# A change to a kernel

A Trainium2 kernel in raw Bass. Each change is traced through the code before it is run; then its result is given, and at the end why.

## The inputs

From the reference program:

~~~python
kernel_name = 'mk_adaln_d1_jaxref_r8_c58ec4'
~~~

The reference program's inputs, by name, type and shape:

~~~text
L0_attn_x: float32 [8, 512, 128]
L0_attn_wq: float32 [1024, 128]
L0_attn_wk: float32 [1024, 128]
L0_attn_wv: float32 [1024, 128]
L0_attn_wo: float32 [128, 1024]
L0_ffn_g_shared: float32 [128]
L0_ffn_W1_s: float32 [2, 128, 512]
L0_ffn_b1_s: float32 [2, 512]
L0_ffn_W2_s: float32 [2, 512, 128]
L0_ffn_b2_s: float32 [2, 128]
L0_ffn_g_routed: float32 [128]
L0_ffn_W1_r: float32 [8, 128, 512]
L0_ffn_b1_r: float32 [8, 512]
L0_ffn_W2_r: float32 [8, 512, 128]
L0_ffn_b2_r: float32 [8, 128]
L0_ffn_centroids: float32 [128, 8]
L0_c: float32 [8, 128]
L0_wmod: float32 [128, 768]
~~~

## The kernel

This version passes the check below. Parts that the changes do not touch are left out, as marked.

~~~python
from contextlib import ExitStack
import concourse.bass as bass
# ... lines 3 to 9 stand in the diff
ds = bass.ds
P = 128
BATCH, SEQ, C = 8, 512, 128
HEADS, DH = 16, 64
CHUNKS = HEADS
GT = SEQ // HEADS
NPOS = GT * CHUNKS
QUADS = BATCH * SEQ // P
GQ = P // GT
# ... lines 19 to 27 stand in the diff
EPS_LN = 1e-5
EPS_RMS = float(2.0 ** -23)
# ... lines 30 to 41 stand in the diff
    def __init__(self, eng, n):
        self.eng, self.n = eng, n
    def __call__(self, sem, per, count):
        if isinstance(self.n, int):
            if self.n * per + count > 0:
                self.eng.wait_ge(sem, self.n * per + count)
        else:
            self.eng.wait_ge(sem, self.n * per + count)
def chain(eng, sem):
    seen = [0]
    def link(ins):
        seen[0] += 1
        ins.then_inc(sem, 1)
        eng.wait_ge(sem, seen[0])
    return link
def prepare(nc, t, dram):
# ... lines 58 to 64 stand in the diff
            sem, ("modB_copied", "var_ready", "std_ready", "z_ready", "zT_done", "hT_ready"))
        dchain, achain, pchain = sem("dve_chain_a"), sem("act_chain_a"), sem("pool_chain_a")
        cT, sc, ec = sb("cT", [P, BATCH]), sb("sc", [P, BATCH]), sb("ec", [P, BATCH])
# ... lines 68 to 74 stand in the diff
        block = ctx.enter_context(nc.Block())
        @block.sync
        def _(sp):
            sp.dma_start(cT[:], dram["cT"]).then_inc(loaded_c, 16)
            sp.dma_start(wmod[:], dram["wmod"]).then_inc(loaded_c, 16)
# ... lines 80 to 85 stand in the diff
        def _(pool):
            link = chain(pool, pchain)
            link(pool.memset(t["ident"][:], 0.0))
# ... lines 89 to 94 stand in the diff
            act.activation(ec[:], cT[:], ACT.Exp, scale=NEG).then_inc(exp_c, 1)
            for b in range(BATCH):
                act.wait_ge(modB_done, b + 1)
                act.activation(t["modB"][:, :, b, :], pmod[:, b % 2, :].rearrange("p (k c) -> p k c", c=C),
                               ACT.Copy).then_inc(modB_copied, 1)
            act.wait_ge(var_ready, 1)
            act.activation(t["rstd"][:], t["var"][:], ACT.Sqrt).then_inc(std_ready, 1)
# ... lines 102 to 122 left out
        def _(dve):
# ... lines 124 to 132 left out
            dve.tensor_scalar(t["var"][:], t["var"][:], EPS_LN, None, ALU.add).then_inc(var_ready, 1)
# ... lines 134 to 138 left out
            for b in range(BATCH + 1):
                if b < BATCH:
                    if b >= 2:
                        dve.wait_ge(zT_done, b - 1)
                    for q in range(QB):
                        k = b * QB + q
                        ins = dve.tensor_scalar(z[:, b % 2, q, :], t["x"][:, k, :], t["mean"][:, k:k + 1],
                                                t["rstd"][:, k:k + 1], ALU.subtract, ALU.mult)
                    ins.then_inc(z_ready, 1)
                if b >= 1:
                    dve.wait_ge(zT_done, b)
                    dve.tensor_scalar(t["hT"][:, (b - 1) * QB:b * QB, :].rearrange("p q c -> p (q c)"),
                                      pT[:, (b - 1) % 2, :], t["caT"][:, b - 1:b], t["saT"][:, b - 1:b],
# ... lines 152 to 166 stand in the diff
        ins = dve.bn_stats(st[:, q, :], t["x"][:, q, :])
    link(ins)
    me, m2e, mo, m2o = (st[:, :, k] for k in (1, 2, 4, 5))
    link(dve.tensor_tensor(t["mean"][:], me, mo, ALU.add))
    link(dve.tensor_tensor(t["var"][:], me, mo, ALU.subtract))
    link(dve.tensor_scalar(t["mean"][:], t["mean"][:], 0.5, None, ALU.mult))
    link(dve.scalar_tensor_tensor(out=t["var"][:], in0=t["var"][:], scalar=C / 4.0, in1=t["var"][:],
                                  op0=ALU.mult, op1=ALU.mult))
# ... lines 175 to 186 stand in the diff
        s_done, max_done, exp_done, rden_done, p_scaled, t_done, t_out = map(
            sem, ("s_done", "max_done", "exp_done", "rden_done", "p_scaled", "t_done", "t_out"))
        pool_turn = sem("pool_turn")
        hq = sb("hq", [P, 2, P])
        Q = sb("Q", [P, 2, GQ, NPOS], F32R)
        KH = sb("KH", [P, 2, GQ, NPOS], F32R)
        KL = sb("KL", [P, 2, GQ, NPOS], F32R)
        V = sb("V", [P, 2, GQ, IT, DH])
        prob = sb("prob", [P, RING_P, NPOS])
# ... lines 196 to 201 stand in the diff
        hT, ident = t["hT"], t["ident"]
# ... lines 203 to 219 stand in the diff
                                   start=True, stop=True)
                mm.then_inc(qk_done, 1)
# ... lines 222 to 228 stand in the diff
                                   hq[:, nxt, slot * GT:(slot + 1) * GT], wv[:, c], start=True, stop=True,
                                   tile_position=(0, c * GT))
                mm.then_inc(v_done, 1)
        def pe_tile(pe, n, k):
            cnt, kq = Count(pe, n), k % KQ
            if within(n, KN, k):
# ... lines 235 to 241 stand in the diff
                                   part[:, par, slot, :], start=(part is KH), stop=(part is KL))
                mm.then_inc(s_done, 1)
                project(pe, n, k)
            kt = k - T_LAG
            if within(n, KN, kt):
                cnt(p_scaled, KN, kt + 1)
                cnt(t_out, KN, kt - RING_T + 1)
                for a in range(IT):
                    mm = pe.transpose(ps_t[:, kt % RING_T, a * P:(a + 1) * P],
                                      prob[:, kt % RING_P, a * P:(a + 1) * P], ident[:])
                mm.then_inc(t_done, 1)
            p, j = (k - PV_LAG) // 8, (k - PV_LAG) % 8
            if within(n, PN, p):
                half, a = j // IT, j % IT
                cols = slice(half * 256, half * 256 + 256)
                if a == 0:
# ... lines 258 to 263 stand in the diff
                    g = 2 * p + m
                    mm = pe.matmul(ps_o[HALF[m], p % 2, cols], V[:, (g // GQ) % 2, g % GQ, a, :],
                                   PT[:, g % GQ, a, cols], start=(j == 0), stop=(a == IT - 1),
                                   tile_position=(0, m * DH), skip_group_check=True)
# ... lines 268 to 274 stand in the diff
                    cnt(v_ready, GN, GQ * (qt + (3 if within(n, KN, k) else 2)))
                y_part = Y_AT.index(kq)
                for c in range(4 * y_part, 4 * y_part + 4):
                    mm = pe.matmul(ps_y, O[:, c, :], t["wo"][:, c * C:(c + 1) * C], start=(c == 0),
# ... lines 279 to 284 stand in the diff
            v = buf[rows, par, :, :].rearrange("p g (c o t) -> p o c g t", o=2, t=GT)
            return v[:, odd, 4 * half:4 * half + 4]
        def o_half(m, p, odd):
            slot = (2 * p + m) % GQ
            return (O[HALF[odd], :, slot * GT:(slot + 1) * GT],
                    ps_o[HALF[m], p % 2, :].rearrange("p (c o t) -> p o c t", o=2, t=GT)[:, odd])
        def before_o(cnt, p, odd):
# ... lines 292 to 298 stand in the diff
                if (k - odd) % KQ in QK_AT:
# ... lines 300 to 306 stand in the diff
            if within(n, KN, k):
                cnt(max_done, KN, k + 1)
                cnt(t_done, KN, k - RING_P + 1)
                r = k % RING_P
                act.activation(prob[:, r, :], ps_s[:, k % RING_S, :], ACT.Exp, bias=nmax[:, r:r + 1],
                               accum_out=den[:, r:r + 1]).then_inc(exp_done, 1)
                act_project(act, n, k)
            kt = k - T_LAG
            if within(n, KN, kt):
# ... lines 316 to 319 left out
                act.activation(PT[:, gt % GQ, :, it * P:(it + 1) * P],
                               ps_t[:, kt % RING_T, :].rearrange("p (a q) -> p a q", a=IT),
                               ACT.Copy).then_inc(t_out, 1)
            p, odd = (k - PV_LAG) // 8 - 1, (k - PV_LAG) % 8
            if odd < 2 and within(n, PN, p):
# ... lines 325 to 342 stand in the diff
                                      into_groups(hi, HALF[0], par, half, odd), ALU.subtract).then_inc(part_lo, 1)
            if kq in V_AT:
# ... lines 345 to 351 stand in the diff
            r = k % RING_P
            if within(n, KN, k):
# ... lines 354 to 356 left out
            p, odd = (k - PV_LAG) // 8 - 1, (k - PV_LAG) % 8
            if odd < 2 and within(n, PN, p):
                before_o(cnt, p, odd)
                o, sums = o_half(0, p, odd)
                dve.tensor_copy(o, sums).then_inc(o_dve, 1)
            if within(n, KN, k):
# ... lines 363 to 369 stand in the diff
            pool.tensor_scalar(prob[:, r, :], prob[:, r, :], rden[:, r:r + 1], 1.0, ALU.mult,
                               ALU.mult).then_inc(p_scaled, 1)
# ... lines 372 to 381 stand in the diff
                    cols = slice(8 * half * GT, 8 * (half + 1) * GT)
                    sp.dma_start(buf[HALF[1], nxt, :, cols].bitcast(F32),
                                 buf[HALF[0], nxt, :, cols].bitcast(F32)).then_inc(k_copied, 16)
# ... lines 385 to 388 left out
                for k in range(KN):
                    tile(eng, n, k)
# ... lines 391 to 584 stand in the diff
    sp.dma_start(raw[:, 0:HID], w1[i]).then_inc(t["w_loaded"][e % RING_W], 16)
    sp.dma_start(raw[:, HID:].rearrange("p (h c) -> p h c", h=HT), w2[i].rearrange("(h p) c -> p h c", p=P)
                 ).then_inc(t["w_loaded"][e % RING_W], 16)
def mix(nc, t, dram):
    with ExitStack() as ctx:
        sem = lambda name: ctx.enter_context(nc.semaphore(name))
        sb = lambda name, shape, dt=F32: ctx.enter_context(nc.sbuf_tensor(name, shape, dt))
        h_done, g_ready, g_hi, g_lo, w2_done = map(sem, ("h_done", "g_ready", "g_hi", "g_lo", "w2_done"))
        y_gated, acc_done, gate_done, gate_out = sem("y_gated"), sem("acc_done"), sem("gate_done"), sem("gate_out")
        gq_ready, gT_done, gT_hi, gT_lo, back_done, res_ready, stored = map(
            sem, ("gq_ready", "gT_done", "gT_hi", "gT_lo", "back_done", "res_ready", "stored"))
        w_scaled, w_hi, w_lo, sel_ready = sem("w_scaled"), sem("w_hi"), sem("w_lo"), sem("sel_ready")
        GH, GL = sb("GH", [P, RING_G, 512], F32R), sb("GL", [P, RING_G, 512], F32R)
        res = sb("res", [P, QB, C])
        gq = sb("gq", [P, QB, E_R])
# ... lines 600 to 607 stand in the diff
        units = [(e, h) for e in range(E) for h in range(HT)]
        U = len(units)
        SUMS = 1 + E_R
        sum_of = lambda e: max(0, e - E_S + 1)
        end_of = lambda s: (E_S + s) * HT - 1
        def within(n, per, index):
            return not isinstance(n, int) or 0 <= n * per + index < BATCH * per
# ... lines 615 to 722 left out
                    ins = dve.tensor_scalar(out, y, t["b2T"][:, 0:1], t["b2T"][:, 1:2], ALU.add, ALU.add)
                else:
                    cnt(gate_out, E_R, s - (0 if si > 0 else E_R))
                    ins = dve.scalar_tensor_tensor(out=out, in0=y, scalar=t["b2T"][:, E_S + s - 1:E_S + s],
                                                   in1=out, op0=ALU.add, op1=ALU.mult)
# ... lines 728 to 741 left out
                    pool.tensor_copy(gq[:], t["gate"][:, ds((n + 1) * QB, QB), :]).then_inc(gq_ready, 1)
# ... lines 743 to 749 left out
        block = ctx.enter_context(nc.Block())
        @block.gpsimd
        def _(pool):
            for e in range(E):
                pool.wait_ge(t["w_loaded"][e % RING_W], 32 * (e // RING_W + 1))
                k = 0 if e < E_S else 1
                pool.tensor_scalar(raw_of(e)[0], raw_of(e)[0], t["g2"][:, k:k + 1], 1.0, ALU.mult,
                                   ALU.mult).then_inc(w_scaled, 1)
                if e == 0:
                    pool.tensor_copy(gq[:], t["gate"][:, 0:QB, :]).then_inc(gq_ready, 1)
            pool_block(pool, 0)
            with pool.Fori(1, BATCH) as n:
                pool_block(pool, n)
        @block.tensor
        def _(pe):
            for u in range(U):
                pe_unit(pe, 0, u)
            with pe.Fori(1, BATCH) as n:
                for u in range(U):
                    pe_unit(pe, n, u)
            for u in range(BACK + 1):
                pe_unit(pe, BATCH, u)
        @block.scalar
        def _(act):
            act_weights(act, 0)
            for u in range(U):
                if u % HT == 1 and u // HT + 1 < E:
                    act_weights(act, u // HT + 1)
                act_unit(act, 0, u)
            with act.Fori(1, BATCH) as n:
                for u in range(U):
                    act_unit(act, n, u)
# ... lines 782 to 784 left out
            dve.tensor_scalar(gT[:].rearrange("p (q c) -> p q c", q=QB), t["ident"][:].unsqueeze(1).to_broadcast([P, QB, P]),
                              0.0, None, ALU.mult).then_inc(sel_ready, 1)
            dve.tensor_tensor(sel[:], t["ident"][:, 0:E_R].unsqueeze(2).to_broadcast([P, E_R, P]),
                              t["ident"][:, LOW:LOW + E_R].unsqueeze(2).to_broadcast([P, E_R, P]),
                              ALU.add).then_inc(sel_ready, 1)
# ... lines 790 to 799 left out
        def _(sp):
            for e in range(RING_W, E):
                sp.wait_ge(w_lo, 2 * (e - RING_W + 1))
                load_expert(sp, t, dram, e)
            out = dram["out"].rearrange("(b q p) c -> b p q c", q=QB, p=P)
            with sp.Fori(0, BATCH) as b:
                sp.wait_ge(res_ready, b * 2 + 2)
                sp.dma_start(out[ds(b, 1)].rearrange("b p q c -> (b p) q c"), res[:]).then_inc(stored, 16)
            sp.wait_ge(stored, 16 * BATCH)
def program(nc, dram):
    with ExitStack() as ctx:
        t = {}
        def keep(name, shape, dt=F32):
            t[name] = ctx.enter_context(nc.sbuf_tensor("t_" + name, shape, dt))
# ... lines 814 to 817 left out
        for name in ("mean", "var", "rstd"):
            keep(name, [P, QUADS])
# ... lines 820 to 842 stand in the diff
           L0_ffn_centroids, L0_c, L0_wmod):
    import numpy as np
# ... lines 845 to 859 left out
    dram = {k[:-5]: nc.dram_tensor(k, v.shape, F32, kind="ExternalInput").ap() for k, v in arrays.items()}
# ... lines 861 to 864 left out
~~~

## The check

Each version is built for the chip and then run in the instruction-level simulator with its race detector on. The run must end, and the outputs must be finite and agree with the reference within bounds. A version can fail by a data race, a semaphore race, a deadlock, NaN or inf, wrong values, a read of memory that it has not written, or a refusal by the build. The simulator fills memory that was never written with NaN and refuses most reads of bytes that still belong to an earlier tile.

## Change 1, to the kernel above

~~~diff
--- before.py
+++ after.py
@@ -3,7 +3,6 @@
 from concourse import mybir
 F32 = mybir.dt.float32
 F32R = mybir.dt.float32r
-BF16 = mybir.dt.bfloat16
 ACT = mybir.ActivationFunctionType
 ALU = mybir.AluOpType
 AX = mybir.AxisListType
@@ -19,9 +18,9 @@
 QB = SEQ // P
 IT = NPOS // P
 KQ = GQ * IT
-PAIR = 2
-KN = PAIR * KQ
-GN = PAIR * GQ
+SQ = QB
+KN = SQ * KQ
+GN = SQ * GQ
 E_S, E_R, HID = 2, 8, 512
 E = E_S + E_R
 HT = HID // P
@@ -30,12 +29,16 @@
 NEG = -1.0
 TOPK = 2
 RING_S, RING_T, RING_P = 2, 2, 4
-STEPS = QUADS // PAIR
+STEPS = QUADS // SQ
+TAIL_DVE = ("y_gated", "x_new", "stats", "mean_var", "var_eps", "rstd_a", "rstd_b", "rstd", "z", "z_scaled", "u",
+            "mean_square", "inv_rms_a", "inv_rms_b", "inv_rms", "un", "un_low", "one_plus", "score", "total",
+            "higher", "same", "inv_total", "same_lower", "before", "rank", "chosen", "gate")
+TAIL_ACT = ("ln_var", "rstd_0", "squares", "ln_square", "inv_rms_0", "un_high", "uT", "exp_logit")
 T_LAG = 3
 QK_AT, V_AT = (0, 4, 8, 12), (2, 5, 9, 11)
 Y_AT = (13, 15)
 PV_LAG = 10
-FN, PN = 4 * PAIR, GN // 2
+FN, PN = 4 * SQ, GN // 2
 RING_H, RING_G, RING_Y, RING_W = 2, 4, 3, 4
 W2_LAG, Y_LAG, SEL, BACK = 2, 3, 2, 8
 class Count:
@@ -58,7 +61,7 @@
     with ExitStack() as ctx:
         sem = lambda name: ctx.enter_context(nc.semaphore(name))
         sb = lambda name, shape, dt=F32: ctx.enter_context(nc.sbuf_tensor(name, shape, dt))
-        loaded_x, loaded_c, loaded_w = sem("loaded_x"), sem("loaded_c"), sem("loaded_w")
+        loaded_x, loaded_c, loaded_w, small_loaded = map(sem, ("loaded_x", "loaded_c", "loaded_w", "small_loaded"))
         ident_ready, exp_c, silu_ready, modT_done, modB_done = map(
             sem, ("ident_ready", "exp_c", "silu_ready", "modT_done", "modB_done"))
         modB_copied, var_ready, std_ready, z_ready, zT_done, hT_ready = map(
@@ -68,7 +71,6 @@
         scB = sb("scB", [P, BATCH, P])
         wmod = sb("wmod", [P, 6 * C])
         z = sb("z", [P, 2, QB, C])
-        gsign = sb("gsign", [P, BATCH, C])
         pmod = ctx.enter_context(nc.psum_tensor("pmod", [P, 2, 512], F32))
         pT = ctx.enter_context(nc.psum_tensor("pT", [P, 2, 512], F32))
         pm = ctx.enter_context(nc.psum_tensor("pm", [P, 2, BATCH], F32))
@@ -80,6 +82,9 @@
             sp.dma_start(t["x"][:], dram["x"].rearrange("(q p) c -> p q c", p=P)).then_inc(loaded_x, 16)
             for name in ("wq", "wk", "wv", "wo"):
                 sp.dma_start(t[name][:], dram[name + "T"]).then_inc(loaded_w, 16)
+            for name in ("cent", "g2", "b1", "b2T"):
+                sp.dma_start(t[name][:], dram[name]).then_inc(small_loaded, 16)
+            sp.wait_ge(small_loaded, 4 * 16)
             sp.wait_ge(loaded_w, 4 * 16)
             sp.wait_ge(loaded_x, 16)
         @block.gpsimd
@@ -89,6 +94,10 @@
             pool.affine_select(out=t["ident"][:], in_=t["ident"][:], compare_op=ALU.not_equal, fill=1.0,
                                base=0, pattern=[[-1, P]], channel_multiplier=1).then_inc(ident_ready, 1)
             link(pool.memset(t["hT"][:, QUADS:QUADS + 2, :], 0.0))
+            link(pool.memset(t["gate"][:, QUADS:QUADS + QB, :], 0.0))
+            link(pool.memset(t["lower"][:], 1.0))
+            link(pool.affine_select(out=t["lower"][:], in_=t["lower"][:], compare_op=ALU.is_gt, fill=0.0, base=0,
+                                    pattern=[[1, E_R], [-1, E_R]], channel_multiplier=0))
         @block.scalar
         def _(act):
             act.wait_ge(loaded_c, 32)
@@ -152,15 +161,6 @@
                                       ALU.mult, ALU.add).then_inc(hT_ready, 1)
             dve.wait_ge(loaded_w, 4 * 16)
             link(dve.tensor_scalar(t["wq"][:], t["wq"][:], float(DH) ** -0.5, None, ALU.mult))
-            dve.wait_ge(modB_copied, BATCH)
-            for k in (0, 3):
-                g = t["modB"][:, k, :, :]
-                link(dve.tensor_scalar(gsign[:], g, 0.0, 2.0, ALU.is_ge, ALU.mult))
-                link(dve.tensor_scalar(gsign[:], gsign[:], -1.0, None, ALU.add))
-                link(dve.tensor_tensor(g, g, gsign[:], ALU.mult))
-                link(dve.tensor_scalar(g, g, 0.25, None, ALU.max))
-                link(dve.tensor_tensor(g, g, gsign[:], ALU.mult))
-            link(dve.tensor_scalar(t["modB"][:, 2, :, :], t["modB"][:, 2, :, :], 1.0, None, ALU.add))
 def layernorm_stats(dve, link, t):
     st = t["stats"]
     for q in range(QUADS):
@@ -175,12 +175,15 @@
     link(dve.tensor_tensor(t["var"][:], t["var"][:], m2e, ALU.add))
     link(dve.tensor_tensor(t["var"][:], t["var"][:], m2o, ALU.add))
     link(dve.tensor_scalar(t["var"][:], t["var"][:], 1.0 / C, None, ALU.mult))
-def attend(nc, t):
+def attend(nc, t, dram):
     with ExitStack() as ctx:
         sem = lambda name: ctx.enter_context(nc.semaphore(name))
         sb = lambda name, shape, dt=F32: ctx.enter_context(nc.sbuf_tensor(name, shape, dt))
         psum = lambda name, n: ctx.enter_context(nc.psum_tensor(name, [P, n, 512], F32))
-        hq_ready, y_done, y_out = sem("hq_ready"), sem("y_done"), sem("y_out")
+        hq_ready, y_done, x_out, ms_done, uT_done, logit_done = map(
+            sem, ("hq_ready", "y_done", "x_out", "ms_done", "uT_done", "logit_done"))
+        tail_dve, tail_act, tail_pool = sem("tail_dve"), sem("tail_act"), sem("tail_pool")
+        mod_step_done = sem("mod_step_done")
         qk_done, part_hi, part_lo, k_copied = sem("qk_done"), sem("part_hi"), sem("part_lo"), sem("k_copied")
         v_done, v_ready = sem("v_done"), sem("v_ready")
         pv_done, o_dve, o_act = sem("pv_done"), sem("o_dve"), sem("o_act")
@@ -196,6 +199,13 @@
         PT = sb("PT", [P, GQ, IT, NPOS])
         O = sb("O", [P, CHUNKS // 2, P])
         nmax, den, rden = (sb(name, [P, RING_P]) for name in ("nmax", "den", "rden"))
+        gsign = prob[:, 0:2, :].rearrange("p r n -> p (r n)").rearrange("p (b c) -> p b c", c=C)
+        xq, uq, unq, uT, gu, sq = (sb(name, [P, C]) for name in ("xq", "uq", "unq", "uT", "gu", "sq"))
+        stats, meanvar = sb("bstats", [P, 6]), sb("meanvar", [P, 2])
+        ve, ms = sb("ve", [P, 2]), sb("ms", [P, 2])
+        rstd2, rr, step, total = (sb(name, [P, 1]) for name in ("rstd2", "rr", "step", "total"))
+        score, rank = sb("score", [P, E_R]), sb("rank", [P, E_R])
+        higher, same = sb("higher", [P, E_R, E_R]), sb("same", [P, E_R, E_R])
         ps_s, ps_t, ps_o, ps_qk, ps_vy = (
             psum("ps_s", RING_S), psum("ps_t", RING_T), psum("ps_o", 2), psum("ps_qk", 1), psum("ps_vy", 1))
         ps_v, ps_y = ps_vy[:, 0, 0:IT * DH], ps_vy[:, 0, IT * DH:IT * DH + C]
@@ -203,17 +213,23 @@
         HALF = (slice(0, DH), slice(DH, P))
         def within(n, per, index):
             return not isinstance(n, int) or 0 <= n * per + index < STEPS * per
+        ND, NA = len(TAIL_DVE), len(TAIL_ACT)
+        def tail(cnt, qt, name):
+            if name in TAIL_DVE:
+                cnt(tail_dve, ND * SQ, ND * qt + TAIL_DVE.index(name) + 1)
+            else:
+                cnt(tail_act, NA * SQ, NA * qt + TAIL_ACT.index(name) + 1)
         def fill_of(k):
             return 4 * (k // KQ + 1) + QK_AT.index(k % KQ)
         def project(pe, n, k):
             cnt, quad, kq = Count(pe, n), k // KQ, k % KQ
-            nxt = 1 - quad
+            nxt = (quad + 1) % 2
             if kq in QK_AT:
                 f = QK_AT.index(kq)
                 w, half = (t["wk"], t["wq"])[f % 2], f // 2
                 cnt(part_lo, FN * 2, 2 * fill_of(k))
                 if f == 0:
-                    cnt(hq_ready, PAIR, quad + 2)
+                    cnt(hq_ready, SQ, quad + 2)
                 for c in range(4):
                     pair = 4 * half + c
                     mm = pe.matmul(ps_qk[:, 0, c * P:(c + 1) * P], w[:, pair * P:(pair + 1) * P], hq[:, nxt, :],
@@ -222,7 +238,7 @@
             if kq in V_AT:
                 slot = V_AT.index(kq)
                 cnt(v_ready, GN, GQ * (quad + 1) + slot)
-                cnt(y_out, PAIR, quad - 1)
+                tail(cnt, quad - 2, "y_gated")
                 wv = t["wv"][:].rearrange("p (a c d) -> p c a d", c=4, d=DH)
                 for c in range(4):
                     mm = pe.matmul(ps_v[c * GT:(c + 1) * GT, :],
@@ -235,7 +251,7 @@
                 par, slot, i = (k // KQ) % 2, kq // IT, k % IT
                 if kq == 0:
                     cnt(part_lo, FN * 2, 8 * (k // KQ + 1))
-                    cnt(k_copied, 64 * PAIR, 64 * (k // KQ + 1))
+                    cnt(k_copied, 64 * SQ, 64 * (k // KQ + 1))
                 cnt(exp_done, KN, k - RING_S + 1)
                 for part in (KH, KL):
                     mm = pe.matmul(ps_s[:, k % RING_S, :], Q[:, par, slot, i * P:(i + 1) * P],
@@ -258,6 +274,8 @@
                     cnt(t_out, KN, 8 * p + IT + 2 * (half + 1))
                 if j == 0:
                     cnt(v_ready, GN, 2 * (p + 1))
+                    if p % 2:
+                        tail(cnt, k // KQ - 3, "exp_logit")
                     cnt(o_dve, 2 * PN, 2 * (p - 1))
                     cnt(o_act, 2 * PN, 2 * (p - 1))
                 for m in range(2):
@@ -268,7 +286,7 @@
                 if j == 7:
                     mm.then_inc(pv_done, 1)
             qt = k // KQ - 1
-            if kq in Y_AT and within(n, PAIR, qt):
+            if kq in Y_AT and within(n, SQ, qt):
                 if kq == Y_AT[0]:
                     cnt(o_dve, 2 * PN, 4 * (qt + 1))
                     cnt(o_act, 2 * PN, 4 * (qt + 1))
@@ -279,6 +297,20 @@
                                    stop=(c == CHUNKS // 2 - 1), skip_group_check=True)
                 if y_part:
                     mm.then_inc(y_done, 1)
+            qt = k // KQ - 2
+            if within(n, SQ, qt):
+                if kq == 12:
+                    p = 2 * (k // KQ - 1) + 1
+                    count = 2 * (p + 1) if within(n, PN, p) else 2 * (p - 1)
+                    cnt(o_dve, 2 * PN, count)
+                    cnt(o_act, 2 * PN, count)
+                    tail(cnt, qt, "un")
+                    pe.transpose(ps_o[:, 1, 0:P], uq[:], ident[:])
+                    pe.transpose(ps_o[:, 1, P:2 * P], unq[:], ident[:]).then_inc(uT_done, 1)
+                if kq == 15:
+                    tail(cnt, qt, "un_low")
+                    pe.matmul(ps_o[:, 1, 2 * P:2 * P + E_R], uT[:], t["cent"][:], start=True,
+                              stop=True).then_inc(logit_done, 1)
         def by_group(rows):
             return ps_qk[rows, 0, :].rearrange("p (c g t) -> p c g t", c=4, g=GQ)
         def into_groups(buf, rows, par, half, odd):
@@ -292,7 +324,7 @@
             if odd == 0:
                 cnt(pv_done, PN, p + 1)
                 if p % 2 == 0:
-                    cnt(y_done, PAIR, p // 2)
+                    cnt(y_done, SQ, p // 2)
         def act_project(act, n, k):
             cnt = Count(act, n)
             for odd in range(2):
@@ -300,7 +332,7 @@
                     ks = k - odd
                     f = QK_AT.index(ks % KQ)
                     cnt(qk_done, FN, fill_of(ks) + 1)
-                    act.activation(into_groups((KH, Q)[f % 2], HALF[0], 1 - ks // KQ, f // 2, odd),
+                    act.activation(into_groups((KH, Q)[f % 2], HALF[0], (ks // KQ + 1) % 2, f // 2, odd),
                                    by_group(HALF[odd]), ACT.Copy).then_inc(part_hi, 1)
         def act_tile(act, n, k):
             cnt = Count(act, n)
@@ -325,18 +357,156 @@
                 before_o(cnt, p, odd)
                 o, sums = o_half(1, p, odd)
                 act.activation(o, sums, ACT.Copy).then_inc(o_act, 1)
-            qt = k // KQ - 2
-            if k % KQ == 0 and within(n, PAIR, qt):
-                cnt(y_done, PAIR, qt + 1)
-                act.activation(hT[:, ds(n * PAIR + qt, 1), :].rearrange("p q c -> p (q c)"), ps_y,
-                               ACT.Copy).then_inc(y_out, 1)
+            act_tail(act, n, k)
+        def tail_at(n, k, offset):
+            qt = (k - offset) // KQ - 2
+            return qt if (k - offset) % KQ == 0 and within(n, SQ, qt) else None
+        def act_tail(act, n, k):
+            cnt = Count(act, n)
+            qt = tail_at(n, k, 2)
+            if qt is not None:
+                tail(cnt, qt, "var_eps")
+                act.activation(ve[:, 1:2], ve[:, 0:1], ACT.Ln).then_inc(tail_act, 1)
+                tail(cnt, qt, "ln_var")
+                act.activation(ve[:, 1:2], ve[:, 1:2], ACT.Exp, scale=-0.5).then_inc(tail_act, 1)
+            qt = tail_at(n, k, 5)
+            if qt is not None:
+                tail(cnt, qt, "u")
+                act.activation(sq[:], uq[:], ACT.Square, accum_out=ms[:, 0:1]).then_inc(tail_act, 1)
+            qt = tail_at(n, k, 7)
+            if qt is not None:
+                tail(cnt, qt, "mean_square")
+                act.activation(ms[:, 1:2], ms[:, 0:1], ACT.Ln).then_inc(tail_act, 1)
+                tail(cnt, qt, "ln_square")
+                act.activation(ms[:, 1:2], ms[:, 1:2], ACT.Exp, scale=-0.5).then_inc(tail_act, 1)
+            qt = tail_at(n, k, 13)
+            if qt is not None:
+                cnt(uT_done, SQ, qt + 1)
+                act.activation(t["unH"][:, ds((n * SQ + qt) * P, P)], ps_o[:, 1, P:2 * P], ACT.Copy
+                               ).then_inc(tail_act, 1)
+                cnt(logit_done, SQ, qt)
+                act.activation(uT[:], ps_o[:, 1, 0:P], ACT.Copy).then_inc(tail_act, 1)
+            qt = tail_at(n, k, 16)
+            if qt is not None:
+                cnt(logit_done, SQ, qt + 1)
+                tail(cnt, qt - 1, "gate")
+                act.activation(score[:], ps_o[:, 1, 2 * P:2 * P + E_R], ACT.Exp, scale=NEG).then_inc(tail_act, 1)
+        def dve_tail(dve, n, k):
+            cnt = Count(dve, n)
+            flat = "p q c -> p (q c)"
+            mod = lambda m: t["modB"][:, m, ds(n + qt // SQ, 1), :].rearrange(flat)
+            this = score[:].unsqueeze(2).to_broadcast([P, E_R, E_R])
+            other = score[:].unsqueeze(1).to_broadcast([P, E_R, E_R])
+            qt = tail_at(n, k, 0)
+            if qt is not None:
+                cnt(y_done, SQ, qt + 1)
+                cnt(x_out, SQ, qt)
+                dve.tensor_tensor(xq[:], ps_y, mod(0), ALU.mult).then_inc(tail_dve, 1)
+                tail(cnt, qt, "y_gated")
+                dve.tensor_tensor(xq[:], xq[:], t["x"][:, ds(n * SQ + qt, 1), :].rearrange(flat), ALU.add).then_inc(tail_dve, 1)
+            qt = tail_at(n, k, 1)
+            if qt is not None:
+                tail(cnt, qt, "x_new")
+                dve.bn_stats(stats[:], xq[:]).then_inc(tail_dve, 1)
+                tail(cnt, qt, "stats")
+                dve.bn_aggr(meanvar[:], stats[:]).then_inc(tail_dve, 1)
+                tail(cnt, qt, "mean_var")
+                dve.tensor_scalar(ve[:, 0:1], meanvar[:, 1:2], EPS_LN, None, ALU.add).then_inc(tail_dve, 1)
+            qt = tail_at(n, k, 3)
+            if qt is not None:
+                tail(cnt, qt, "rstd_0")
+                dve.tensor_scalar(step[:], ve[:, 1:2], ve[:, 1:2], ve[:, 0:1], ALU.mult, ALU.mult
+                                  ).then_inc(tail_dve, 1)
+                tail(cnt, qt, "rstd_a")
+                dve.tensor_scalar(step[:], step[:], -0.5, 1.5, ALU.mult, ALU.add).then_inc(tail_dve, 1)
+                tail(cnt, qt, "rstd_b")
+                dve.tensor_scalar(rstd2[:], step[:], ve[:, 1:2], None, ALU.mult).then_inc(tail_dve, 1)
+                tail(cnt, qt, "rstd")
+                cnt(uT_done, SQ, qt)
+                dve.tensor_scalar(uq[:], xq[:], meanvar[:, 0:1], rstd2[:], ALU.subtract, ALU.mult
+                                  ).then_inc(tail_dve, 1)
+            qt = tail_at(n, k, 4)
+            if qt is not None:
+                tail(cnt, qt, "z")
+                dve.tensor_tensor(uq[:], uq[:], mod(2), ALU.mult).then_inc(tail_dve, 1)
+                tail(cnt, qt, "z_scaled")
+                dve.tensor_tensor(uq[:], uq[:], mod(1), ALU.add).then_inc(tail_dve, 1)
+            qt = tail_at(n, k, 6)
+            if qt is not None:
+                tail(cnt, qt, "squares")
+                dve.tensor_scalar(ms[:, 0:1], ms[:, 0:1], 1.0 / C, EPS_RMS, ALU.mult, ALU.add).then_inc(tail_dve, 1)
+            qt = tail_at(n, k, 8)
+            if qt is not None:
+                tail(cnt, qt, "inv_rms_0")
+                dve.tensor_scalar(step[:], ms[:, 1:2], ms[:, 1:2], ms[:, 0:1], ALU.mult, ALU.mult
+                                  ).then_inc(tail_dve, 1)
+                tail(cnt, qt, "inv_rms_a")
+                dve.tensor_scalar(step[:], step[:], -0.5, 1.5, ALU.mult, ALU.add).then_inc(tail_dve, 1)
+                tail(cnt, qt, "inv_rms_b")
+                dve.tensor_scalar(rr[:], step[:], ms[:, 1:2], None, ALU.mult).then_inc(tail_dve, 1)
+                tail(cnt, qt, "inv_rms")
+                dve.tensor_scalar(unq[:], uq[:], rr[:], None, ALU.mult).then_inc(tail_dve, 1)
+            qt = tail_at(n, k, 14)
+            if qt is not None:
+                tail(cnt, qt, "uT")
+                cols = ds((n * SQ + qt) * P, P)
+                dve.tensor_tensor(t["unL"][:, cols], ps_o[:, 1, P:2 * P], t["unH"][:, cols], ALU.subtract
+                                  ).then_inc(tail_dve, 1)
+            qt = tail_at(n, k, 17)
+            if qt is not None:
+                tail(cnt, qt, "exp_logit")
+                dve.tensor_scalar(score[:], score[:], 1.0, None, ALU.add).then_inc(tail_dve, 1)
+                tail(cnt, qt, "one_plus")
+                dve.reciprocal(score[:], score[:]).then_inc(tail_dve, 1)
+            qt = tail_at(n, k, 18)
+            if qt is not None:
+                tail(cnt, qt, "score")
+                dve.tensor_reduce(total[:], score[:], AX.X, ALU.add).then_inc(tail_dve, 1)
+                dve.tensor_tensor(higher[:], other, this, ALU.is_gt).then_inc(tail_dve, 1)
+                dve.tensor_tensor(same[:], other, this, ALU.is_equal).then_inc(tail_dve, 1)
+            qt = tail_at(n, k, 19)
+            if qt is not None:
+                tail(cnt, qt, "same")
+                dve.reciprocal(total[:], total[:]).then_inc(tail_dve, 1)
+                dve.tensor_tensor(same[:], same[:], t["lower"][:], ALU.mult).then_inc(tail_dve, 1)
+                tail(cnt, qt, "same_lower")
+                dve.tensor_tensor(higher[:], higher[:], same[:], ALU.add).then_inc(tail_dve, 1)
+            qt = tail_at(n, k, 20)
+            if qt is not None:
+                tail(cnt, qt, "before")
+                dve.tensor_reduce(rank[:], higher[:], AX.X, ALU.add).then_inc(tail_dve, 1)
+                tail(cnt, qt, "rank")
+                dve.scalar_tensor_tensor(out=rank[:], in0=rank[:], scalar=TOPK - 0.5, in1=score[:], op0=ALU.is_lt,
+                                         op1=ALU.mult).then_inc(tail_dve, 1)
+            qt = tail_at(n, k, 21)
+            if qt is not None:
+                tail(cnt, qt, "chosen")
+                dve.tensor_scalar(t["gate"][:, ds(n * SQ + qt, 1), :].rearrange(flat), rank[:], total[:], None, ALU.mult
+                                  ).then_inc(tail_dve, 1)
+        def mod_step(dve, i):
+            if i == 10:
+                dve.tensor_scalar(t["modB"][:, 2, :, :], t["modB"][:, 2, :, :], 1.0, None, ALU.add
+                                  ).then_inc(mod_step_done, 1)
+            if i >= 10:
+                return
+            g = t["modB"][:, 0 if i < 5 else 3, :, :]
+            if i:
+                dve.wait_ge(mod_step_done, i)
+            if i % 5 == 0:
+                dve.tensor_scalar(gsign, g, 0.0, 2.0, ALU.is_ge, ALU.mult).then_inc(mod_step_done, 1)
+            if i % 5 == 1:
+                dve.tensor_scalar(gsign, gsign, -1.0, None, ALU.add).then_inc(mod_step_done, 1)
+            if i % 5 == 3:
+                dve.tensor_scalar(g, g, 0.25, None, ALU.max).then_inc(mod_step_done, 1)
+            if i % 5 in (2, 4):
+                dve.tensor_tensor(g, g, gsign, ALU.mult).then_inc(mod_step_done, 1)
         def dve_project(dve, n, k):
             cnt, quad, kq = Count(dve, n), k // KQ, k % KQ
             for late in (1, 2):
                 if (k - late) % KQ in QK_AT:
                     ks, odd = k - late, late - 1
                     f = QK_AT.index(ks % KQ)
-                    par, half = 1 - ks // KQ, f // 2
+                    par, half = (ks // KQ + 1) % 2, f // 2
                     cnt(part_hi, 2 * FN, 2 * fill_of(ks) + odd + 1)
                     hi, lo = ((KH, KL), (Q, Q))[f % 2]
                     dve.tensor_tensor(into_groups(lo, HALF[f % 2], par, half, odd), by_group(HALF[odd]),
@@ -345,7 +515,7 @@
                 slot = V_AT.index(kq)
                 cnt(v_done, GN, GQ * (quad + 1) + slot + 1)
                 cnt(pv_done, PN, 2 * (quad - 1) + slot // 2 + 1)
-                dve.tensor_copy(V[:, 1 - quad, slot, :, :], ps_v.rearrange("p (a d) -> p a d", d=DH)
+                dve.tensor_copy(V[:, (quad + 1) % 2, slot, :, :], ps_v.rearrange("p (a d) -> p a d", d=DH)
                                 ).then_inc(v_ready, 1)
         def dve_tile(dve, n, k):
             cnt = Count(dve, n)
@@ -363,7 +533,21 @@
                 cnt(exp_done, KN, k + 1)
                 dve.reciprocal(rden[:, r:r + 1], den[:, r:r + 1]).then_inc(rden_done, 1)
                 dve_project(dve, n, k)
+            dve_tail(dve, n, k)
+        def pool_tail(pool, n, k):
+            cnt, qt = Count(pool, n), k // KQ - 2
+            if k % KQ == 5 and within(n, SQ, qt):
+                tail(cnt, qt, "u")
+                gb = t["modB"][:, 3, ds(n + qt // SQ, 1), :].rearrange("p q c -> p (q c)")
+                pool.tensor_tensor(gu[:], uq[:], gb, ALU.mult).then_inc(tail_pool, 1)
+                cnt(tail_pool, SQ, qt + 1)
+                pool.tensor_tensor(t["x"][:, ds(n * SQ + qt, 1), :].rearrange("p q c -> p (q c)"), xq[:], gu[:],
+                                   ALU.add).then_inc(x_out, 1)
         def pool_tile(pool, n, k):
+            if within(n, KN, k):
+                pool_scale(pool, n, k)
+            pool_tail(pool, n, k)
+        def pool_scale(pool, n, k):
             cnt, r = Count(pool, n), k % RING_P
             cnt(rden_done, KN, k + 1)
             pool.sem_inc(pool_turn, 1)
@@ -372,10 +556,10 @@
             if k % KQ == 1:
                 quad = k // KQ
                 cnt(qk_done, FN, 4 * (quad + 1))
-                pool.tensor_copy(hq[:, quad, :], hT[:, ds(n * PAIR + quad + 2, 1), :].rearrange("p q c -> p (q c)")
+                pool.tensor_copy(hq[:, quad % 2, :], hT[:, ds(n * SQ + quad + 2, 1), :].rearrange("p q c -> p (q c)")
                                  ).then_inc(hq_ready, 1)
         def copy_keys(sp, n, quad):
-            cnt, nxt = Count(sp, n), 1 - quad
+            cnt, nxt = Count(sp, n), (quad + 1) % 2
             for half in range(2):
                 for buf, ready in ((KH, part_hi), (KL, part_lo)):
                     cnt(ready, 2 * FN, 2 * (4 * (quad + 1) + 2 * half + 1))
@@ -391,194 +575,45 @@
         block = ctx.enter_context(nc.Block())
         @block.sync
         def _(sp):
-            copy_keys(sp, -1, 1)
+            copy_keys(sp, -1, SQ - 1)
             with sp.Fori(0, STEPS) as n:
-                for quad in range(PAIR):
+                for quad in range(SQ):
                     copy_keys(sp, n, quad)
             sp.wait_ge(k_copied, 64 * (QUADS + 1))
+            sp.wait_ge(hq_ready, QUADS + 2)
+            for e in range(RING_W):
+                load_expert(sp, t, dram, e)
         @block.tensor
         def _(pe):
-            for k in range(KQ, KN):
+            for k in range(KN - KQ, KN):
                 project(pe, -1, k)
             steps(pe, pe_tile)
-            for k in range(KQ + 1):
+            for k in range(2 * KQ + 6):
                 pe_tile(pe, STEPS, k)
         @block.scalar
         def _(act):
-            for k in range(KQ, KN):
+            for k in range(KN - KQ, KN):
                 act_project(act, -1, k)
             steps(act, act_tile)
-            for k in range(KQ + 1):
+            for k in range(2 * KQ + 6):
                 act_tile(act, STEPS, k)
         @block.vector
         def _(dve):
-            for k in range(KQ, KN):
+            for k in range(KN - KQ, KN):
                 dve_project(dve, -1, k)
+                mod_step(dve, k - (KN - KQ))
+            dve.wait_ge(mod_step_done, 11)
             steps(dve, dve_tile)
-            for k in range(KQ + 1):
+            for k in range(2 * KQ + 6):
                 dve_tile(dve, STEPS, k)
         @block.gpsimd
         def _(pool):
             for quad in range(2):
                 pool.tensor_copy(hq[:, quad, :], hT[:, quad, :]).then_inc(hq_ready, 1)
+            pool.wait_ge(mod_step_done, 11)
             steps(pool, pool_tile)
-def route(nc, t, dram):
-    with ExitStack() as ctx:
-        sem = lambda name: ctx.enter_context(nc.semaphore(name))
-        sb = lambda name, shape, dt=F32: ctx.enter_context(nc.sbuf_tensor(name, shape, dt))
-        (small_loaded, y_used, x_ready, unT_hi, lower_ready, var_ready, std_ready, u_ready, ms_ready, mse_ready, rms_ready, un_ready,
-         tr_done, uT_ready, unT_ready, logit_done, logit_ready, expl) = map(
-            sem, ("small_loaded", "y_used", "x_ready", "unT_hi", "lower_ready", "var_ready2", "std_ready2", "u_ready", "ms_ready", "mse_ready",
-                  "rms_ready", "un_ready", "tr_done", "uT_ready", "unT_ready", "logit_done", "logit_ready", "expl"))
-        dchain, pchain = sem("dve_chain_c"), sem("pool_chain_c")
-        z = sb("z2", [P, 2, QB, C])
-        sq = sb("sq", [P, 2, C])
-        un = sb("un", [P, 2, QB, C])
-        ms, rr = sb("ms", [P, QUADS]), sb("rr", [P, QUADS])
-        uT = sb("uT", [P, 2, 512])
-        logit = sb("logit", [P, QUADS, E_R])
-        lower = sb("lower", [P, E_R, E_R], BF16)
-        gt_, eq = sb("gt_", [P, QUADS, E_R, E_R], BF16), sb("eq", [P, QUADS, E_R, E_R], BF16)
-        gu = sb("gu", [P, QB, C])
-        rank, ssum = sb("rank", [P, QUADS, E_R]), sb("ssum", [P, QUADS])
-        p_u = ctx.enter_context(nc.psum_tensor("p_u", [P, 2, 512], F32))
-        p_n = ctx.enter_context(nc.psum_tensor("p_n", [P, 2, 512], F32))
-        p_l = ctx.enter_context(nc.psum_tensor("p_l", [P, 2, 512], F32))
-        block = ctx.enter_context(nc.Block())
-        x, y = t["x"], t["hT"]
-        @block.sync
-        def _(sp):
-            for name in ("cent", "g2", "b1", "b2T"):
-                sp.dma_start(t[name][:], dram[name]).then_inc(small_loaded, 16)
-            sp.wait_ge(y_used, 1)
-            for e in range(RING_W):
-                load_expert(sp, t, dram, e)
-            sp.wait_ge(small_loaded, 4 * 16)
-        @block.gpsimd
-        def _(pool):
-            link = chain(pool, pchain)
-            link(pool.memset(lower[:], 1.0))
-            pool.affine_select(out=lower[:], in_=lower[:], compare_op=ALU.is_gt, fill=0.0, base=0,
-                               pattern=[[1, E_R], [-1, E_R]], channel_multiplier=0).then_inc(lower_ready, 1)
-            for b in range(BATCH):
-                sl = slice(b * QB, (b + 1) * QB)
-                pool.wait_ge(u_ready, b + 1)
-                if b:
-                    pool.wait_ge(x_ready, 2 * b)
-                gb = t["modB"][:, 3, b, :].unsqueeze(1).to_broadcast([P, QB, C])
-                pool.tensor_tensor(gu[:], t["u"][:, sl, :], gb, ALU.mult).then_inc(x_ready, 1)
-                pool.wait_ge(x_ready, 2 * b + 1)
-                pool.tensor_tensor(x[:, sl, :], x[:, sl, :], gu[:], ALU.add).then_inc(x_ready, 1)
-        @block.scalar
-        def _(act):
-            act.wait_ge(var_ready, 1)
-            act.activation(t["rstd"][:], t["var"][:], ACT.Sqrt).then_inc(std_ready, 1)
-            for k in range(QUADS):
-                if k % QB == 0:
-                    act.wait_ge(u_ready, k // QB + 1)
-                if k >= 2:
-                    act.wait_ge(ms_ready, k - 1)
-                act.activation(sq[:, k % 2, :], t["u"][:, k, :], ACT.Square, accum_out=ms[:, k:k + 1]).then_inc(ms_ready, 1)
-            act.wait_ge(mse_ready, 1)
-            act.activation(rr[:], rr[:], ACT.Sqrt).then_inc(rms_ready, 1)
-            for b in range(BATCH + 1):
-                if b < BATCH:
-                    act.wait_ge(tr_done, b + 1)
-                    if b >= 2:
-                        act.wait_ge(logit_done, b - 1)
-                    act.activation(t["unH"][:, b * 512:(b + 1) * 512], p_n[:, b % 2, :], ACT.Copy).then_inc(unT_hi, 1)
-                    act.activation(uT[:, b % 2, :], p_u[:, b % 2, :], ACT.Copy).then_inc(uT_ready, 1)
-                if b >= 1:
-                    act.wait_ge(logit_done, b)
-                    act.activation(logit[:, (b - 1) * QB:b * QB, :],
-                                   p_l[:, (b - 1) % 2, 0:QB * E_R].rearrange("p (q e) -> p q e", e=E_R),
-                                   ACT.Copy).then_inc(logit_ready, 1)
-            act.wait_ge(logit_ready, BATCH)
-            act.activation(logit[:], logit[:], ACT.Exp, scale=NEG).then_inc(expl, 1)
-        @block.tensor
-        def _(pe):
-            pe.wait_ge(small_loaded, 4 * 16)
-            for b in range(BATCH + 1):
-                if b < BATCH:
-                    pe.wait_ge(un_ready, b + 1)
-                    if b >= 2:
-                        pe.wait_ge(uT_ready, b - 1)
-                        pe.wait_ge(unT_ready, b - 1)
-                    for q in range(QB):
-                        pe.transpose(p_u[:, b % 2, q * P:(q + 1) * P], t["u"][:, b * QB + q, :], t["ident"][:])
-                        mm = pe.transpose(p_n[:, b % 2, q * P:(q + 1) * P], un[:, b % 2, q, :], t["ident"][:])
-                    mm.then_inc(tr_done, 1)
-                if b >= 1:
-                    pe.wait_ge(uT_ready, b)
-                    if b >= 3:
-                        pe.wait_ge(logit_ready, b - 2)
-                    for q in range(QB):
-                        mm = pe.matmul(p_l[:, (b - 1) % 2, q * E_R:(q + 1) * E_R], uT[:, (b - 1) % 2, q * P:(q + 1) * P],
-                                       t["cent"][:], start=True, stop=True)
-                    mm.then_inc(logit_done, 1)
-        @block.vector
-        def _(dve):
-            link = chain(dve, dchain)
-            def spread(k, b):
-                return t["modB"][:, k, b, :].unsqueeze(1).to_broadcast([P, QB, C])
-            for b in range(BATCH):
-                yb = y[:, b * QB:(b + 1) * QB, :]
-                ins = dve.tensor_tensor(yb, yb, spread(0, b), ALU.mult)
-            link(ins)
-            for b in range(BATCH):
-                sl = slice(b * QB, (b + 1) * QB)
-                ins = dve.tensor_tensor(x[:, sl, :], x[:, sl, :], y[:, sl, :], ALU.add)
-            ins.then_inc(y_used, 1)
-            dve.wait_ge(y_used, 1)
-            layernorm_stats(dve, link, t)
-            dve.tensor_scalar(t["var"][:], t["var"][:], EPS_LN, None, ALU.add).then_inc(var_ready, 1)
-            dve.wait_ge(std_ready, 1)
-            link(dve.reciprocal(t["rstd"][:], t["rstd"][:]))
-            for b in range(BATCH):
-                sl = slice(b * QB, (b + 1) * QB)
-                for k in range(b * QB, (b + 1) * QB):
-                    ins = dve.tensor_scalar(z[:, b % 2, k % QB, :], x[:, k, :], t["mean"][:, k:k + 1],
-                                            t["rstd"][:, k:k + 1], ALU.subtract, ALU.mult)
-                link(ins)
-                link(dve.tensor_tensor(t["u"][:, sl, :], z[:, b % 2, :, :], spread(2, b), ALU.mult))
-                dve.tensor_tensor(t["u"][:, sl, :], t["u"][:, sl, :], spread(1, b), ALU.add).then_inc(u_ready, 1)
-            dve.wait_ge(ms_ready, QUADS)
-            dve.tensor_scalar(rr[:], ms[:], 1.0 / C, EPS_RMS, ALU.mult, ALU.add).then_inc(mse_ready, 1)
-            dve.wait_ge(rms_ready, 1)
-            link(dve.reciprocal(rr[:], rr[:]))
-            for b in range(BATCH + 1):
-                if b < BATCH:
-                    if b >= 2:
-                        dve.wait_ge(tr_done, b - 1)
-                    for k in range(b * QB, (b + 1) * QB):
-                        ins = dve.tensor_scalar(un[:, b % 2, k % QB, :], t["u"][:, k, :], rr[:, k:k + 1], None, ALU.mult)
-                    ins.then_inc(un_ready, 1)
-                if b >= 1:
-                    dve.wait_ge(unT_hi, b)
-                    cols = slice((b - 1) * 512, b * 512)
-                    dve.tensor_tensor(t["unL"][:, cols], p_n[:, (b - 1) % 2, :], t["unH"][:, cols],
-                                      ALU.subtract).then_inc(unT_ready, 1)
-            dve.wait_ge(expl, 1)
-            score = logit
-            link(dve.tensor_scalar(score[:], score[:], 1.0, None, ALU.add))
-            link(dve.reciprocal(score[:], score[:]))
-            link(dve.tensor_reduce(ssum[:], score[:], AX.X, ALU.add))
-            link(dve.reciprocal(ssum[:], ssum[:]))
-            this = score[:].unsqueeze(3).to_broadcast([P, QUADS, E_R, E_R])
-            other = score[:].unsqueeze(2).to_broadcast([P, QUADS, E_R, E_R])
-            link(dve.tensor_tensor(gt_[:], other, this, ALU.is_gt))
-            link(dve.tensor_tensor(eq[:], other, this, ALU.is_equal))
-            dve.wait_ge(lower_ready, 1)
-            flat = "p e f -> p (e f)"
-            link(dve.tensor_tensor(eq[:].rearrange("p q e f -> p q (e f)"), eq[:].rearrange("p q e f -> p q (e f)"),
-                                   lower[:].rearrange(flat).unsqueeze(1).to_broadcast([P, QUADS, E_R * E_R]), ALU.mult))
-            link(dve.tensor_tensor(gt_[:], gt_[:], eq[:], ALU.add))
-            link(dve.tensor_reduce(rank[:], gt_[:], AX.X, ALU.add))
-            link(dve.scalar_tensor_tensor(out=rank[:], in0=rank[:], scalar=TOPK - 0.5, in1=score[:], op0=ALU.is_lt,
-                                          op1=ALU.mult))
-            link(dve.memset(t["gate"][:, QUADS:QUADS + QB, :], 0.0))
-            link(dve.tensor_tensor(t["gate"][:, 0:QUADS, :], rank[:], ssum[:].unsqueeze(2).to_broadcast([P, QUADS, E_R]),
-                                   ALU.mult))
+            for k in range(2 * KQ + 6):
+                pool_tile(pool, STEPS, k)
 def load_expert(sp, t, dram, e):
     w1, w2, i = (dram["w1s"], dram["w2s"], e) if e < E_S else (dram["w1r"], dram["w2r"], e - E_S)
     raw = t["hT"][:].rearrange("p q c -> p (q c)")[:, 2 * (e % RING_W) * HID:2 * (e % RING_W + 1) * HID]
@@ -600,8 +635,9 @@
         gT = sb("gT", [P, 512], F32R)
         sel = sb("sel", [P, E_R, P], F32R)
         LOW = 32
-        room = t["u"][:].rearrange("p q c -> p (q c)").rearrange("p (k n) -> p k n", n=512)
-        G, acc, part = room[:, 0:RING_G, :], room[:, RING_G, :], room[:, RING_G + 1:RING_G + 4, :]
+        G = sb("G", [P, RING_G, 512])
+        acc_, part = sb("acc", [P, 512]), sb("part", [P, 3, 512])
+        acc = acc_[:]
         psum = lambda name, n: ctx.enter_context(nc.psum_tensor(name, [P, n, 512], F32))
         p_h, p_y, p_g, p_t = psum("p_h", RING_H), psum("p_y", RING_Y), psum("p_g", 2), psum("p_t", 1)
         raw = t["hT"][:].rearrange("p q c -> p (q c)")
@@ -820,23 +856,22 @@
         keep("stats", [P, QUADS, 6])
         keep("saT", [P, BATCH])
         keep("caT", [P, BATCH])
+        for name in ("unH", "unL"):
+            keep(name, [P, QUADS * P], F32R)
+        keep("b1", [P, E * HT])
+        keep("b2T", [P, E])
+        keep("cent", [P, E_R])
+        keep("g2", [P, 2])
+        keep("lower", [P, E_R, E_R])
+        keep("gate", [P, QUADS + QB, E_R])
+        t["w_loaded"] = [ctx.enter_context(nc.semaphore("w_loaded%d" % i)) for i in range(RING_W)]
         with ExitStack() as first:
             for name in ("wq", "wk", "wv", "wo"):
                 t[name] = first.enter_context(nc.sbuf_tensor("t_" + name, [P, CHUNKS * DH], F32))
             prepare(nc, t, dram)
-            attend(nc, t)
-        keep("u", [P, QUADS, C])
-        for name in ("unH", "unL"):
-            keep(name, [P, QUADS * P], F32R)
+            attend(nc, t, dram)
         for name in ("w1H", "w1L", "w2H", "w2L"):
             keep(name, [P, E, HID], F32R)
-        keep("b1", [P, E * HT])
-        keep("b2T", [P, E])
-        keep("cent", [P, E_R])
-        keep("g2", [P, 2])
-        keep("gate", [P, QUADS + QB, E_R])
-        t["w_loaded"] = [ctx.enter_context(nc.semaphore("w_loaded%d" % i)) for i in range(RING_W)]
-        route(nc, t, dram)
         mix(nc, t, dram)
 def kernel(L0_attn_x, L0_attn_wq, L0_attn_wk, L0_attn_wv, L0_attn_wo, L0_ffn_g_shared, L0_ffn_W1_s, L0_ffn_b1_s,
            L0_ffn_W2_s, L0_ffn_b2_s, L0_ffn_g_routed, L0_ffn_W1_r, L0_ffn_b1_r, L0_ffn_W2_r, L0_ffn_b2_r,
~~~

### Trace

1. Hunks in order.
- Constants: BF16 goes. PAIR=2 becomes SQ=QB=512//128=4, so KN=64, GN=16, FN=16, PN=8, STEPS=32//4=8. TAIL_DVE and TAIL_ACT name the tail steps.
- prepare: small loads move in; pool fills `gate` padding and `lower`; the modB fix-up and its `modB_copied` wait leave DVE's section there.
- attend: new semaphores `tail_dve`, `tail_act`, `x_out`, `uT_done`, `logit_done`, `mod_step_done`; new small buffers; `gsign` aliases `prob[:, 0:2]`; parity becomes `(quad + 1) % 2`.
- PE: transposes and logits go into `ps_o` bank 1 at kq 12 and 15.
- ACT, DVE, Pool: `act_tail`, `dve_tail`, `pool_tail`; drains run to 2*KQ+6=38 tiles; the sync queue loads experts.
- route is removed; mix gets its own G, acc, part; `keep` calls move earlier.

2. Does attend still fit? Kept buffers: x 16384, hT 17408, modB 16384, ident 512, mean/var/rstd 384, stats 768, saT/caT 64, unH/unL 32768, b1/b2T/cent/g2 240, lower 256, gate 1152, weights 16384: 102704. The shapes of x, hT, modB and ident are taken from their uses, since those lines are left out. attend: hq 1024, Q/KH/KL 49152, V 8192, prob 8192, PT 32768, O 4096, three rings 48, six [P,128] 3072, the rest 640: 107184. The total is 209888 bytes. The Trainium skill's SBUF page gives about 208 KiB usable, 212992 bytes, so some 3 KiB remain for padding.

3. Does the prologue start? With n=-1 and k=48..63, quad=3 and nxt=0. `cnt(hq_ready, SQ, quad + 2)` is -4+5=1. `cnt(part_lo, FN * 2, 2 * fill_of(k))` is -32+32=0, so no wait. `v_ready` is -16+16+slot. `tail(cnt, quad - 2, "y_gated")` is negative, so no wait. All of these are met by the two pool copies and the flow of the fills.

4. Is `gsign` overwritten early? Steps i=0..9 wait on `mod_step_done` one by one, and DVE waits for 11 before `steps`. ACT's first Exp into `prob` needs `max_done` 1, which DVE issues after that wait. The Pool engine also waits for 11. The alias is held by `dve.wait_ge(mod_step_done, 11)`.

5. Is bank 1 of `ps_o` shared safely? For qt=0, kq 12 is k=44, with p=3, and PE waits `o_dve` and `o_act` for 8, after the odd group's evacuation at k=42, 43. DVE's `un_low` waits for "uT", and PE's logits wait for "un_low". The next odd group, p=5 at k=50, waits for `exp_logit` of 50//16-3=0. So each engine's turn in the bank is named by a wait, if the tail counters mean what the names say.

6. That condition needs counting. `tail` waits for `ND * qt + TAIL_DVE.index(name) + 1`, with ND=28 (indices y_gated 0, x_new 1, ..., un_low 16, one_plus 17, ..., gate 27). This is valid only if DVE issues all 28 steps of one qt before the first step of the next.
The offsets in `dve_tail` run 0, 1, 3, 4, 6, 8, 14, 17, 18, 19, 20, 21. `tail_at` returns `(k - offset) // KQ - 2`, and a new qt starts every 16 tiles. Offsets 17 to 21 therefore belong to tiles after the next qt has begun.

7. Run DVE with n=0. At k=32, offset 0 gives (32)//16-2=0: y_gated, then a wait for 1, then x_new; count 2. At k=33: waits 2, 3, 4; count 5. k=35: rstd_a, rstd_b, rstd, z; count 9. k=36: z_scaled, u; 11. k=38: mean_square; 12. k=40: four more; 16. k=46: un_low; 17.
qt=0's one_plus is at k-17=32, so k=49.
At k=48, offset 0 gives 48//16-2=1, and `within(0, 4, 1)` holds. DVE issues
`dve.tensor_tensor(xq[:], ps_y, mod(0), ALU.mult).then_inc(tail_dve, 1)`
and `tail_dve` becomes 18. The next line is `tail(cnt, qt, "y_gated")` with qt=1: `wait_ge(tail_dve, 28*1+0+1)`, that is 29.

8. Could anything else raise the count to 29? Every `.then_inc(tail_dve, 1)` printed is in `dve_tail`, on DVE's own queue. The eleven missing increments are qt=0's one_plus to gate, at k=49..53, behind the wait in the same instruction stream. The Trainium skill's DVE page treats the queue as one in-order queue, so none can pass it. The wait never ends.

9. Is the stopping tile really reached at k=48? The loop body for n=0 covers KN=64 tiles, as `for k in range(KN): tile(eng, n, k)` shows. The peeling of n=0 is in left-out lines, but `within` and the negative indices need the first trip as a plain 0. If it were not peeled, the unfiltered trip would fare worse. Before k=48, `cnt(y_done, SQ, 2)` is met by PE at k=47, and `cnt(x_out, SQ, 1)` by Pool at k=37, after "u" (count 11), which is reached at k=36.

10. Does ACT share the fault? NA=8. ACT's offsets are 2, 5, 7, 13, 16. At k=48 offset 16 is qt=0's exp_logit, before offset 2 of qt=1 at k=50. ACT's order matches its list, so only DVE's counter is broken. ACT's `tail(cnt, qt - 1, "gate")` is skipped for qt=0, since it comes to 0.

11. Does an earlier failure come first? The removed `modB_copied` wait on DVE is backed within prepare by DVE's wait on `std_ready`, raised by ACT after the modB copies, and by the block's end. `gu`, `uq`, `xq` and `unq` reuse is ordered through `x_out` and `uT_done`; with qt=0 there is no reuse before k=48. The expert loads wait for `hq_ready` 34, which is never reached once DVE stops.

12. Weighing: the self-wait of DVE for 29 at 18 holds on every schedule and is met at the fourth quad's first tile. After it ACT, PE and Pool starve on `max_done` and `rden_done`. No certain earlier race or wrong read appeared. The forecast is a deadlock.

Verdict before the run: it deadlocks (chance of passing: 4 in 100).

### Result

The version deadlocked.

~~~text
DeadlockException: Deadlock detected!
simulate(): machine quiescent with 31 timeline(s) still parked — deadlock:
  core 0 I-1133: parked on SemWait { wait: SyncWait { sync_type: semaphore, id: 128, ant_name: Some("tail_dve"), wait_mode: sem_ge_imm, wait_value: Some(29), wait_reg: None }, receive_overhead_ns: 29 }
  core 0 I-3034: parked on SemWait { wait: SyncWait { sync_type: semaphore, id: 142, ant_name: Some("max_done"), wait_mode: sem_ge_imm, wait_value: Some(50), wait_reg: None }, receive_overhead_ns: 4 }
  core 0 I-367: parked on SemWait { wait: SyncWait { sync_type: semaphore, id: 133, ant_name: Some("part_hi"), wait_mode: sem_ge_reg, wait_value: None, wait_reg: Some("SP_tmp_364") }, receive_overhead_ns: 0 }
  core 0 I-4344: parked on SemWait { wait: SyncWait { sync_type: semaphore, id: 128, ant_name: Some("tail_dve"), wait_mode: sem_ge_imm, wait_value: Some(29), wait_reg: None }, receive_overhead_ns: 7 }
[cut]
~~~

## Trying a fix

Steps 6 to 8 of the trace found this fault: I-4344 is parked on `tail_dve` for 29, while `one_plus` to `gate` of the first quad lie behind that wait. A repair needs a count that follows each issue order, so the eleven late steps get their own semaphore.

~~~diff
--- before.py
+++ after.py
@@ -32,6 +32,7 @@
 STEPS = QUADS // SQ
 TAIL_DVE = ("y_gated", "x_new", "stats", "mean_var", "var_eps", "rstd_a", "rstd_b", "rstd", "z", "z_scaled", "u",
-            "mean_square", "inv_rms_a", "inv_rms_b", "inv_rms", "un", "un_low", "one_plus", "score", "total",
-            "higher", "same", "inv_total", "same_lower", "before", "rank", "chosen", "gate")
+            "mean_square", "inv_rms_a", "inv_rms_b", "inv_rms", "un", "un_low")
+TAIL_LATE = ("one_plus", "score", "total", "higher", "same", "inv_total", "same_lower", "before", "rank",
+             "chosen", "gate")
 TAIL_ACT = ("ln_var", "rstd_0", "squares", "ln_square", "inv_rms_0", "un_high", "uT", "exp_logit")
 T_LAG = 3
@@ -184,4 +185,5 @@
             sem, ("hq_ready", "y_done", "x_out", "ms_done", "uT_done", "logit_done"))
         tail_dve, tail_act, tail_pool = sem("tail_dve"), sem("tail_act"), sem("tail_pool")
+        tail_late = sem("tail_late")
         mod_step_done = sem("mod_step_done")
         qk_done, part_hi, part_lo, k_copied = sem("qk_done"), sem("part_hi"), sem("part_lo"), sem("k_copied")
@@ -214,8 +216,10 @@
         def within(n, per, index):
             return not isinstance(n, int) or 0 <= n * per + index < STEPS * per
-        ND, NA = len(TAIL_DVE), len(TAIL_ACT)
+        ND, NA, NL = len(TAIL_DVE), len(TAIL_ACT), len(TAIL_LATE)
         def tail(cnt, qt, name):
             if name in TAIL_DVE:
                 cnt(tail_dve, ND * SQ, ND * qt + TAIL_DVE.index(name) + 1)
+            elif name in TAIL_LATE:
+                cnt(tail_late, NL * SQ, NL * qt + TAIL_LATE.index(name) + 1)
             else:
                 cnt(tail_act, NA * SQ, NA * qt + TAIL_ACT.index(name) + 1)
@@ -456,32 +460,32 @@
             if qt is not None:
                 tail(cnt, qt, "exp_logit")
-                dve.tensor_scalar(score[:], score[:], 1.0, None, ALU.add).then_inc(tail_dve, 1)
+                dve.tensor_scalar(score[:], score[:], 1.0, None, ALU.add).then_inc(tail_late, 1)
                 tail(cnt, qt, "one_plus")
-                dve.reciprocal(score[:], score[:]).then_inc(tail_dve, 1)
+                dve.reciprocal(score[:], score[:]).then_inc(tail_late, 1)
             qt = tail_at(n, k, 18)
             if qt is not None:
                 tail(cnt, qt, "score")
-                dve.tensor_reduce(total[:], score[:], AX.X, ALU.add).then_inc(tail_dve, 1)
-                dve.tensor_tensor(higher[:], other, this, ALU.is_gt).then_inc(tail_dve, 1)
-                dve.tensor_tensor(same[:], other, this, ALU.is_equal).then_inc(tail_dve, 1)
+                dve.tensor_reduce(total[:], score[:], AX.X, ALU.add).then_inc(tail_late, 1)
+                dve.tensor_tensor(higher[:], other, this, ALU.is_gt).then_inc(tail_late, 1)
+                dve.tensor_tensor(same[:], other, this, ALU.is_equal).then_inc(tail_late, 1)
             qt = tail_at(n, k, 19)
             if qt is not None:
                 tail(cnt, qt, "same")
-                dve.reciprocal(total[:], total[:]).then_inc(tail_dve, 1)
-                dve.tensor_tensor(same[:], same[:], t["lower"][:], ALU.mult).then_inc(tail_dve, 1)
+                dve.reciprocal(total[:], total[:]).then_inc(tail_late, 1)
+                dve.tensor_tensor(same[:], same[:], t["lower"][:], ALU.mult).then_inc(tail_late, 1)
                 tail(cnt, qt, "same_lower")
-                dve.tensor_tensor(higher[:], higher[:], same[:], ALU.add).then_inc(tail_dve, 1)
+                dve.tensor_tensor(higher[:], higher[:], same[:], ALU.add).then_inc(tail_late, 1)
             qt = tail_at(n, k, 20)
             if qt is not None:
                 tail(cnt, qt, "before")
-                dve.tensor_reduce(rank[:], higher[:], AX.X, ALU.add).then_inc(tail_dve, 1)
+                dve.tensor_reduce(rank[:], higher[:], AX.X, ALU.add).then_inc(tail_late, 1)
                 tail(cnt, qt, "rank")
                 dve.scalar_tensor_tensor(out=rank[:], in0=rank[:], scalar=TOPK - 0.5, in1=score[:], op0=ALU.is_lt,
-                                         op1=ALU.mult).then_inc(tail_dve, 1)
+                                         op1=ALU.mult).then_inc(tail_late, 1)
             qt = tail_at(n, k, 21)
             if qt is not None:
                 tail(cnt, qt, "chosen")
                 dve.tensor_scalar(t["gate"][:, ds(n * SQ + qt, 1), :].rearrange(flat), rank[:], total[:], None, ALU.mult
-                                  ).then_inc(tail_dve, 1)
+                                  ).then_inc(tail_late, 1)
         def mod_step(dve, i):
             if i == 10:
~~~

Offsets 0 to 14 finish 17 steps before the next quad starts, and offsets 17 to 21 finish 11 before the next quad's late steps, so both counts follow issue order. `y_gated` of the second quad makes 18 and is awaited as 18. Waits on `gate` follow the new count. One semaphore is added and no SBUF. The main risk is a race or a wrong value in the fused tail or in left-out lines, hidden so far by the deadlock. Chance of passing: 77 in 100.

The patched version passed the check.

The pass confirms that splitting the count ends the deadlock and that no second fault showed in the fused tail, though the patched version was not run on a chip. The patch cures the fault. `tail_late` follows the late steps' issue order and moves no step, so the tail still overlaps the next quad. It costs one semaphore, and the printed code shows no other count that needs the split.

## Why change 1 failed

The rule comes from the code: a wait computed as steps per `qt` times `qt` plus an index is right only if the semaphore's increments are issued in that order, all of one `qt` before any of the next. Before the change, `route` ran in its own block after `attend`. Its DVE steps used `link`, which counts each increment as it is issued, or semaphores of their own, so no index formula had to match an overlapped order.

A chip would hang as well, since the wait stands ahead of its own increments and the Trainium skill's tensor engine page calls DVE's queue strict FIFO.

The trace in hindsight. The trace's forecast was right. Steps 6 to 8 decided it, and their counts of 28, 17, 18 and 29 and the tiles k=48 and 49 to 53 recount correctly.

Step 12 is false where it says "ACT, PE and Pool starve on `max_done` and `rden_done`": no printed PE line waits on either. At k=50 PE's `exp_done` wait of 49 is met, and `project` then waits for `tail_dve` at 29.

Step 9 left the peeling of n=0 open; the message's `sem_ge_imm` with 29 settles it. Step 11 rested on left-out lines for DVE's `std_ready` wait. Step 2 inferred some shapes. Step 3's "so no wait" for `part_lo` holds only at k=48: at k=52, 56 and 60 `2 * fill_of(k)` is 34, 36 and 38, so PE waits for 2, 4 and 6. Step 4 is false for i=0, which `if i:` lets through without a wait; neither slip touches the verdict. The trace named no second fault, and the patched version passed without one showing.

To carry over. When a software-pipelined tail counts all its steps on one semaphore per engine, compare the largest tile offset with the tiles between two starts. If the offset is at least that distance, write out the actual increment order across two trips and check it against the index formula.
